# A change to a kernel

A Trainium2 kernel in raw Bass. Each change is traced through the code before it is run; then its result is given, and at the end why.

## The inputs

The reference program's inputs, by name, type and shape:

~~~text
x: float32 [2, 1024, 256]
ctx_1024: float32 [2, 64, 256]
L0_xattn_Wq: float32 [256, 256]
L0_xattn_bq: float32 [256]
L0_xattn_Wk: float32 [256, 256]
L0_xattn_bk: float32 [256]
L0_xattn_Wv: float32 [256, 256]
L0_xattn_bv: float32 [256]
L0_ffn_Wq: float32 [256, 512]
L0_ffn_Wkv: float32 [256, 1024]
L0_ffn_Ws: float32 [256, 8]
L0_ffn_Wo: float32 [8, 64, 256]
L0_ffn_bo: float32 [8, 256]
~~~

## The kernel

This version passes the check below. Parts that the changes do not touch are left out, as marked.

~~~python
from contextlib import ExitStack
import concourse.bass as bass
from concourse import mybir
P = 128
F32 = mybir.dt.float32
F32R = mybir.dt.float32r
ALU = mybir.AluOpType
ACT = mybir.ActivationFunctionType
AX = mybir.AxisListType
LN_EPS = 1e-5
TOP_K = 3
def build(nc, x, ctx_in, wq1, bq1, wk1, bk1, wv1, bv1, wq2, wkv2, ws2, wo2, bo2, out):
    B, T, C = x.shape
    KEYS = ctx_in.shape[1]
    H, DH, _ = wo2.shape
    HD = H * DH
    CC = C // P
    NT = T // P
    G = B * NT
    U = B * H
    SCALE = float(DH) ** -0.5
    HALF = 512
    NH = T // HALF
    ONES = DH
    VLO = DH + 2
    VW = 2 * DH + 2
    NPH = 4
    LAG = 2
    FIRST_MAX, GATES_AT = 6, 7
    ACT_NORMS = 12
    BIAS_AT = 10
    WEIGH_AT = 1
    WL = 16
    WR = T // WL
    assert B == 2 and C == CC * P and B * KEYS == P and 2 * DH == P and U * NT == P and NT == 8
    base_d = nc.dram_tensor("base_d", (P, G, C), F32, kind="Internal").ap()
    v_d = nc.dram_tensor("v_d", (B, H, P, NT * DH), F32, kind="Internal").ap()
    gate_d = nc.dram_tensor("gate_d", (3, P, P), F32, kind="Internal").ap()
    weight_d = nc.dram_tensor("weight_d", (B, T), F32, kind="Internal").ap()
    with ExitStack() as top:
        sem_names = {}
        def sem(name):
            sem_names[name] = top.enter_context(nc.semaphore(name))
            return sem_names[name]
        def sb(name, shape, dt=F32, stack=top):
            return stack.enter_context(nc.sbuf_tensor(name, shape, dt))
# ... lines 47 to 64 left out
        weight = sb("weight", [WR, WL])
        def overlay(*stages):
            widest, got = 0, []
            for named in stages:
                size = sum(w * 4 for _, w in ((n, _width(s)) for n, s, _ in named))
                widest = max(widest, size)
                with ExitStack() as own:
                    got.append([sb(n, s, d, own) for n, s, d in named])
            sb(f"room{len(rooms)}", [P, widest // 4])
            rooms.append(widest)
            return got
        def _width(shape):
            n = 1
            for s in shape[1:]:
                n *= s
            return n
        rooms = []
        (wv_raw, wv_hi, wv_lo), stacks1 = overlay(
            [("wv_raw", [P, CC, HD], F32), ("wv_hi", [P, CC, HD], F32R), ("wv_lo", [P, CC, HD], F32R)],
            [(f"{n}1", [P, T], F32R) for n in ("kk", "qq", "k1", "qm")])
        kk, qq, k1, qm = zip(stacks0, stacks1)
        (xT_hi, xT_lo), (wo_raw, wo_hi, wo_lo, base0) = overlay(
            [("xT_hi", [P, CC, B * T], F32R), ("xT_lo", [P, CC, B * T], F32R)],
            [("wo_raw", [P, H, C], F32), ("wo_hi", [P, H, C], F32R), ("wo_lo", [P, H, C], F32R),
             ("base0", [P, NT, C], F32)])
        (x_sb, xn, xnT, logits, gate_st), (o_st,) = overlay(
            [("x_sb", [P, G, C], F32), ("xn", [P, G, C], F32), ("xnT", [P, CC, B * T], F32),
             ("logits", [2 * H, B * T], F32), ("gate_st", [P, B * T], F32R)],
            [("o_st", [P, B, H, T], F32R)])
        (ctx_sb, ctxT, wk_sb, wv_sb, wq_sb, wkT, wvT, kT1, foldT, fold_b, v1, prob1, probT,
         bk_sb, bq_sb, bq_col, bv_sb, bo_raw, bo_hi, bo_lo, shift,
         stats, mean_var, rstd, mx1, sum1, rsum1, g_exp, g_sig, g_rank, g_unit, g_hi, g_lo, g_unitT, before), \
            (prob, prob_hi, prob_lo, num, wide, o_hi), (base1,) = overlay(
            [("ctx_sb", [P, C], F32), ("ctxT", [P, CC, P], F32), ("wk_sb", [P, CC, C], F32),
             ("wv_sb", [P, CC, C], F32), ("wq_sb", [P, CC, C], F32), ("wkT", [P, CC, C], F32),
             ("wvT", [P, CC, C], F32), ("kT1", [P, CC, P], F32), ("foldT", [P, CC, P], F32),
             ("fold_b", [1, P], F32), ("v1", [P, B, 2, C], F32),
             ("prob1", [P, B, NT * KEYS], F32), ("probT", [P, B, NT * KEYS], F32), ("bk_sb", [1, C], F32),
             ("bq_sb", [1, C], F32), ("bq_col", [P, CC], F32), ("bv_sb", [1, C], F32), ("bo_raw", [P, C], F32), ("bo_hi", [P, C], F32R),
             ("bo_lo", [P, C], F32R),
             ("shift", [P, G], F32),
             ("stats", [P, G, 6], F32), ("mean_var", [P, G, 2], F32), ("rstd", [P, G], F32),
             ("mx1", [P, G], F32), ("sum1", [P, G], F32), ("rsum1", [P, G], F32),
             ("g_exp", [P, G, H], F32), ("g_sig", [P, G, H], F32), ("g_rank", [P, G, H], F32),
             ("g_unit", [P, P], F32), ("g_hi", [P, P], F32R), ("g_lo", [P, P], F32R),
             ("g_unitT", [P, 3, P], F32), ("before", [P, H, H], F32)],
            [("prob", [P, 2, T], F32), ("prob_hi", [P, NPH, T], F32R),
             ("prob_lo", [P, 2, T], F32R), ("num", [DH + 1, T], F32), ("wide", [DH, T], F32),
             ("o_hi", [DH, T], F32R)],
            [("base1", [P, NT, C], F32)])
        STAGES = 4
        v_stage = xnT[:, :, :].rearrange("p c n -> p (c n)").rearrange("p (s h t d) -> p s h t d", s=STAGES, h=H, t=2)
        psS = top.enter_context(nc.psum_tensor("psS", [P, 2, T], F32))
        psM = top.enter_context(nc.psum_tensor("psM", [P, T], F32))
        psO = top.enter_context(nc.psum_tensor("psO", [P, T], F32))
        def bank(n):
            return psS[:, n // 2, (n % 2) * HALF:(n % 2 + 1) * HALF]
        def pair_bank(g):
            r = g // 2 % 4
            whole = bank(2 + r) if r < 2 else psO[:, (r - 2) * HALF:(r - 1) * HALF]
            return whole[:, g % 2 * C:(g % 2 + 1) * C]
        def final_half(g):
            if g < NT:
                return psM[:, (g % 2) * HALF:(g % 2) * HALF + C]
            banks = (bank(0), bank(1), bank(2), bank(3), psO[:, 0:HALF], psO[:, HALF:2 * HALF], psM[:, 0:HALF], psM[:, HALF:2 * HALF])
            return banks[g - NT][:, 0:C]
# ... lines 131 to 188 left out
        wqk_split = sem("wqk_split")
        qk_done = sem("qk_done")
        qk_hi_kept = sem("qk_hi_kept")
        qk_lo_kept = sem("qk_lo_kept")
# ... lines 193 to 195 left out
        rest_set = [sem(f"rest_set{b}") for b in range(B)]
        v_fetched = sem("v_fetched")
        v_split = sem("v_split")
        max_scores = sem("max_scores")
        max_found = sem("max_found")
        max_turned = sem("max_turned")
        max_split = sem("max_split")
        max_set = sem("max_set")
        scores_done = sem("scores_done")
        exp_done = sem("exp_done")
        hi_done = sem("hi_done")
        lo_done = sem("lo_done")
        pv_done = sem("pv_done")
        num_kept = sem("num_kept")
        den_moved = sem("den_moved")
        gate_fetched = sem("gate_fetched")
        rden_done = sem("rden_done")
        weight_done = sem("weight_done")
        weight_stored = sem("weight_stored")
        wide_fetched = sem("wide_fetched")
        out_split = sem("out_split")
        o_set = sem("o_set")
        last_o_set = sem("last_o_set")
        wo_landed = sem("wo_landed")
        wo_split = sem("wo_split")
        base_fetched = sem("base_fetched")
        proj_done = sem("proj_done")
        final_done = sem("final_done")
        out_stored = sem("out_stored")
        x_tiles = x.rearrange("b (t p) c -> p (b t) c", p=P)
        out_tiles = out.rearrange("b (t p) c -> p (b t) c", p=P)
        wq_heads = wq2.rearrange("(cc p) n -> p cc n", p=P)
        wkv_heads = wkv2.rearrange("(cc p) n -> p cc n", p=P)
        gate_rows = gate_d[0].rearrange("r (a i) -> (r a) i", i=WL)
        def unit(h, b):
            return B * h + b
        block = top.enter_context(nc.Block())
        @block.sync
        def _(sp):
            for i in range(4):
                w = G // 4
                sp.dma_start(x_sb[:, i * w:(i + 1) * w, :], x_tiles[:, i * w:(i + 1) * w, :]).then_inc(x_in[i], 16)
                if i == 0:
                    sp.dma_start(ctx_sb[:, :], ctx_in.rearrange("b k c -> (b k) c")).then_inc(ctx_landed, 16)
                    for w_sb, w_in in ((wk_sb, wk1), (wv_sb, wv1), (wq_sb, wq1)):
                        sp.dma_start(w_sb[:, :, :], w_in.rearrange("(dd p) c -> p dd c", p=P)).then_inc(ctx_landed, 16)
                    for b_sb, b_in in ((bk_sb, bk1), (bq_sb, bq1), (bv_sb, bv1)):
                        sp.dma_start(b_sb[:, :], b_in.rearrange("(a c) -> a c", a=1)).then_inc(ctx_landed, 16)
            sp.dma_start(ws_raw[:, :, :], ws2.rearrange("(cc p) h -> p cc h", p=P)).then_inc(small_landed, 16)
# ... lines 245 to 248 left out
            def fetch_wqk(h):
                if not (isinstance(h, int) and h == 0):
                    sp.wait_ge(wqk_split, 2 * h)
                sp.dma_start(wqk_raw[:, :, 0:DH], wq_heads[:, :, bass.ds(h * DH, DH)]).then_inc(wqk_landed, 16)
                sp.dma_start(wqk_raw[:, :, DH:2 * DH], wkv_heads[:, :, bass.ds(h * DH, DH)]).then_inc(wqk_landed, 16)
            def stack_pairs(v, b):
                if isinstance(v, int) and v < B:
                    if v == 1:
                        sp.wait_ge(v_done, G)
                    sp.wait_ge(qk_lo_kept, v + 1)
                else:
                    sp.wait_ge(stacks_free, v - 1)
                hi, lo = qk_hi[b], qk_lo[b]
                for dst, src in ((kk[b][0:DH, :], hi[DH:P, :]), (kk[b][DH:P, :], hi[DH:P, :]),
                                 (qq[b][0:DH, :], hi[0:DH, :]), (qq[b][DH:P, :], lo[0:DH, :])):
                    sp.dma_start(dst.bitcast(F32), src.bitcast(F32)).then_inc(pairs_set, 16)
            def stack_rest(b, first=False):
                if first:
                    sp.wait_ge(stacks_cleared[b], 1)
                for dst, src in ((k1[b][0:DH, :], qk_lo[b][DH:P, :]), (qm[b][0:DH, :], qk_hi[b][0:DH, :])):
                    sp.dma_start(dst.bitcast(F32), src.bitcast(F32)).then_inc(rest_set[b], 16)
            def fetch_v(v, h, b):
                if not (isinstance(v, int) and v == 0):
                    sp.wait_ge(v_split, 2 * v)
                sp.dma_start(v_raw[:, :, :], v_d[b, bass.ds(h, 1)].rearrange("a p (t d) -> p (a t) d", d=DH)).then_inc(v_fetched, 16)
            def set_max(v, b):
                sp.wait_ge(max_split, 2 * (v + 1))
                for part in range(2):
                    sp.dma_start(qm[b][DH + part:DH + part + 1, :].bitcast(F32).rearrange("a (t p) -> a t p", p=P),
                                 neg_max[:, part, :].bitcast(F32)).then_inc(max_set, 16)
            def weigh(w, b):
                first = isinstance(w, int) and w == 0
                if not first:
                    sp.wait_ge(weight_done, w)
                sp.dma_start(gate[:, :], gate_rows[bass.ds(w * WR, WR), :]).then_inc(gate_fetched, 16)
                sp.wait_ge(num_kept, w + 1)
                sp.dma_start(den[:, :], num[DH:DH + 1, :].rearrange("a (t p) -> a t p", p=WL)).then_inc(den_moved, 16)
                sp.wait_ge(weight_done, w + 1)
                sp.dma_start(weight_d[b].rearrange("(t p) -> t p", p=WL), weight[:, :]).then_inc(weight_stored, 16)
                sp.wait_ge(weight_stored, 16 * (w + 1))
                sp.dma_start(wide[:, :], weight_d[b:b + 1, :].broadcast_to([DH, T])).then_inc(wide_fetched, 16)
            fetch_wqk(0)
            fetch_wqk(1)
# ... lines 292 to 296 left out
            sp.wait_ge(bo_split, 3)
            for part, row in enumerate((0, 32)):
                sp.dma_start(gate_st[row:row + H, :].bitcast(F32),
                             gate_d[1 + part].rearrange("(h g) i -> h (g i)", h=H)).then_inc(gates_back, 16)
            set_max(0, 0)
            stack_pairs(1, 1)
# ... lines 303 to 305 left out
            sp.wait_ge(base_done, NT)
            sp.dma_start(base_d, x_sb[:, :, :]).then_inc(base_stored, 16)
            def head(h, first=False, last=False, ahead=True):
                for b in range(B):
                    u = unit(h, b)
                    if not (last and b == B - 1):
                        stack_rest((b + 1) % B, first and b == 0)
                        fetch_v(u + 1, h + (b + 1) // B, (b + 1) % B)
                    if b == 0 and ahead:
                        fetch_wqk(h + 2)
                    if not (first and b == 0):
                        weigh(u - 1, (b + 1) % B)
                    if not last:
                        stack_pairs(u + 2, b)
                    if not (last and b == B - 1):
                        set_max(u + 1, (b + 1) % B)
            head(0, first=True)
            with sp.Fori(1, H - 2) as h:
                head(h)
            head(H - 2, ahead=False)
            head(H - 1, last=True, ahead=False)
            sp.wait_ge(qk_done, U)
            for part in range(2):
                sp.dma_start(wo_raw[part * DH:(part + 1) * DH, :, :], wo2.rearrange("h d c -> d h c")).then_inc(wo_landed, 16)
            sp.dma_start(base0[:, :, :], base_d[:, 0:NT, :]).then_inc(base_fetched, 16)
            sp.wait_ge(lo_done, NT * U)
            sp.dma_start(base1[:, :, :], base_d[:, NT:G, :]).then_inc(base_fetched, 16)
            weigh(U - 1, (U - 1) % B)
            sp.wait_ge(out_split, 3 * U)
            for part, src in enumerate((o_hi, num)):
                sp.dma_start(o_st[part * DH:(part + 1) * DH, B - 1, H - 1, :].bitcast(F32), src[0:DH, :].bitcast(F32)).then_inc(last_o_set, 16)
            for g in range(G):
                sp.wait_ge(final_done, g + 1)
                sp.dma_start(out_tiles[:, g, :], (base0, base1)[g // NT][:, g % NT, :]).then_inc(out_stored, 16)
            sp.wait_ge(out_stored, 16 * G)
        @block.gpsimd
        def _(pool):
            nc.gpsimd.memset(ident[:, :], 0.0).then_inc(consts_set, 1)
            nc.gpsimd.memset(ones_row[:, :], 1.0).then_inc(consts_done, 1)
            nc.gpsimd.memset(before[:, :, :], 1.0).then_inc(consts_set, 1)
            nc.gpsimd.memset(zero[:, :], 0.0).then_inc(consts_set, 1)
            pool.wait_ge(consts_set, 3)
            nc.gpsimd.affine_select(out=ident[:, :], in_=ident[:, :], compare_op=ALU.not_equal, fill=1.0,
                                    base=0, pattern=[[-1, P]], channel_multiplier=1).then_inc(consts_done, 1)
            nc.gpsimd.affine_select(out=before[:, :, :], in_=before[:, :, :], compare_op=ALU.is_gt, fill=0.0,
                                    base=0, pattern=[[1, H], [-1, H]], channel_multiplier=0).then_inc(consts_done, 1)
            for b in range(B):
                last = nc.gpsimd.memset(v_st[b][:, :, ONES:ONES + 2].bitcast(F32), 1.0)
            last.then_inc(consts_done, 1)
            def round_to(dst, src):
                return nc.gpsimd.tensor_tensor(dst, src, zero[:, :].unsqueeze(2).broadcast_to(src.shape), ALU.add)
            def split_wqk(h):
                pool.wait_ge(wqk_landed, 32 * (h + 1))
                if not (isinstance(h, int) and h == 0):
                    pool.wait_ge(qk_done, B * h)
                round_to(wqk_hi[:, :, :], wqk_raw[:, :, :]).then_inc(wqk_split, 1)
                pool.wait_ge(wqk_split, 2 * h + 1)
                nc.gpsimd.tensor_tensor(wqk_lo[:, :, :], wqk_raw[:, :, :], wqk_hi[:, :, :], ALU.subtract).then_inc(wqk_split, 1)
            def split_v(v, b):
                pool.wait_ge(v_fetched, 16 * (v + 1))
                if not (isinstance(v, int) and v < B):
                    pool.wait_ge(pv_done, NT * (v - 1))
                round_to(v_st[b][:, :, 0:DH], v_raw[:, :, :]).then_inc(v_split, 1)
                pool.wait_ge(v_split, 2 * v + 1)
                nc.gpsimd.tensor_tensor(v_st[b][:, :, VLO:VLO + DH], v_raw[:, :, :], v_st[b][:, :, 0:DH],
                                        ALU.subtract).then_inc(v_split, 1)
            def finish(w, h, b):
                pool.wait_ge(wide_fetched, 16 * (w + 1))
                if not (isinstance(w, int) and w == 0):
                    pool.wait_ge(o_set, 32 * w)
                nc.gpsimd.tensor_tensor(o_hi[:, :], num[0:DH, :], wide[:, :], ALU.mult).then_inc(out_split, 1)
                pool.wait_ge(out_split, 3 * w + 1)
                nc.gpsimd.tensor_tensor(num[0:DH, :], num[0:DH, :], wide[:, :], ALU.mult).then_inc(out_split, 1)
                pool.wait_ge(out_split, 3 * w + 2)
                nc.gpsimd.tensor_tensor(num[0:DH, :], num[0:DH, :], o_hi[:, :], ALU.subtract).then_inc(out_split, 1)
                if isinstance(w, int) and w == 0:
                    pool.wait_ge(base_stored, 16)
                pool.wait_ge(out_split, 3 * w + 3)
                for part, src in enumerate((o_hi, num)):
                    pool.dma_start(o_st[part * DH:(part + 1) * DH, b, bass.ds(h, 1), :].bitcast(F32).rearrange("p a t -> p (a t)"),
                                   src[0:DH, :].bitcast(F32)).then_inc(o_set, 16)
            def store_v(r):
                pool.wait_ge(v_kept, 2 * r + 2)
                b, t = divmod(2 * r, NT)
                pool.dma_start(v_d[b, :, :, t * DH:(t + 2) * DH].rearrange("h p n -> p h n"),
                               v_stage[:, r % STAGES].rearrange("p h t d -> p h (t d)")).then_inc(v_stored[r % STAGES], 16)
            nc.gpsimd.memset(bo_raw[:, :], 0.0).then_inc(bo_cleared, 1)
            split_wqk(0)
            pool.wait_ge(small_landed, 48)
            nc.gpsimd.tensor_tensor(ws_parts[:, :, 0, :], ws_raw[:, :, :], zero[:, :].unsqueeze(2).broadcast_to([P, CC, H]),
                                    ALU.add).then_inc(ws_split, 1)
            pool.wait_ge(ws_split, 1)
            nc.gpsimd.tensor_tensor(ws_parts[:, :, 1, :], ws_raw[:, :, :], ws_parts[:, :, 0, :], ALU.subtract).then_inc(ws_split, 1)
            pool.wait_ge(wv_landed, 16)
            round_to(wv_hi[:, :, :], wv_raw[:, :, :]).then_inc(wv_split, 1)
            pool.wait_ge(wv_split, 1)
            nc.gpsimd.tensor_tensor(wv_lo[:, :, :], wv_raw[:, :, :], wv_hi[:, :, :], ALU.subtract).then_inc(wv_split, 1)
            nc.gpsimd.tensor_copy(bo_hi[:, :], bo_raw[:, :]).then_inc(bo_split, 1)
            pool.wait_ge(bo_split, 1)
            nc.gpsimd.tensor_tensor(bo_lo[:, :], bo_raw[:, :], bo_hi[:, :], ALU.subtract).then_inc(bo_split, 1)
            nc.gpsimd.memset(gate_st[:, :].bitcast(F32), 0.0).then_inc(bo_split, 1)
            split_wqk(1)
            for r in range(G // 2):
                store_v(r)
            pool.wait_ge(v_done, G)
            pool.wait_ge(wqk_split, 4)
            nc.gpsimd.memset(k1[1][DH:P, :].bitcast(F32), 1.0)
            nc.gpsimd.memset(qm[1][DH:P, :].bitcast(F32), 0.0).then_inc(stacks_cleared[1], 1)
            pool.wait_ge(stacks_cleared[1], 1)
            split_v(0, 0)
            def head(h, first=False, last=False, ahead=True):
                for b in range(B):
                    u = unit(h, b)
                    if b == B - 1 and ahead:
                        split_wqk(h + 2)
                    if not (last and b == B - 1):
                        split_v(u + 1, (b + 1) % B)
                    if not (first and b == 0):
                        finish(u - 1, h if b else h - 1, (b + 1) % B)
            head(0, first=True)
            with pool.Fori(1, H - 2) as h:
                head(h)
            head(H - 2, ahead=False)
            head(H - 1, last=True, ahead=False)
        @block.scalar
        def _(act):
            act.wait_ge(ctx_turned, 1)
            act.copy(ctxT[:, :, :], psO[:, 0:C]).then_inc(ctx_kept, 1)
            act.copy(wkT[:, :, :], psO[:, HALF:HALF + CC * C]).then_inc(ctx_kept, 1)
            act.copy(wvT[:, :, :], psM[:, 0:CC * C]).then_inc(ctx_kept, 1)
            def std(n):
                act.wait_ge(eps_added, n + 1)
                part = rstd[:, (n % B) * NT:(n % B + 1) * NT]
                act.activation(part, part, ACT.Sqrt).then_inc(std_done, 1)
            std(0)
            std(1)
            act.wait_ge(kv1_done, 1)
            act.copy(kT1[:, :, :], psO[:, 0:C]).then_inc(kv1_kept, 1)
            act.copy(bq_col[:, :], psM[:, HALF:HALF + CC]).then_inc(kv1_kept, 1)
            act.wait_ge(v1_cleared, 1)
            for b in range(B):
# ... lines 447 to 449 left out
            def norm_half(n):
                act.wait_ge(shift_done, n - B + 1)
                for g in range(n % B * NT, NT if n == B else ACT_NORMS):
                    act.activation(xn[:, g, :], x_sb[:, g, :], ACT.Identity, bias=shift[:, g:g + 1],
                                   scale=rstd[:, g:g + 1]).then_inc(xn2_done, 1)
            def keep_xnT(k):
                act.wait_ge(xn_turned, k + 1)
                act.copy(xnT[:, :, 2 * k * P:(2 * k + 2) * P].rearrange("p c (g q) -> p g c q", q=P),
                         bank(k % 4).rearrange("p (g c q) -> p g c q", g=2, c=CC)).then_inc(xnT_kept, 1)
            def keep_xT_hi(k):
                act.wait_ge(xn_turned, G // 2 + k + 1)
                act.copy(xT_hi[:, :, 2 * k * P:(2 * k + 2) * P].rearrange("p c (g q) -> p g c q", q=P),
                         bank(k % 4).rearrange("p (g c q) -> p g c q", g=2, c=CC)).then_inc(xT_hi_kept, 1)
            for k in range(2):
                keep_xnT(k)
            act.wait_ge(fold_done, 1)
            act.copy(foldT[:, :, :], psM[:, 0:C]).then_inc(fold_kept, 1)
            act.copy(fold_b[:, :], psM[0:1, HALF:HALF + P]).then_inc(fold_kept, 1)
            for k in range(2, G // 2):
                keep_xnT(k)
            for b in range(B):
                act.wait_ge(sub1_done, b + 1)
                act.activation(prob1[:, b, :], prob1[:, b, :], ACT.Exp).then_inc(exp1_done, 1)
                act.wait_ge(prob1_turned, b + 1)
                act.copy(probT[:, b, :], bank(b)).then_inc(probT_kept, 1)
            def keep_qk_hi(z, b, src=psM):
                act.wait_ge(qk_done, z + 1)
                act.copy(qk_hi[b][:, :], src[:, :]).then_inc(qk_hi_kept, 1)
            std(2)
            norm_half(2)
# ... lines 480 to 487 left out
            for c in range(4):
                act.wait_ge(logits_done, c + 1)
                act.copy(logits[:, c * HALF:(c + 1) * HALF], psM[0:2 * H, (c % 2) * HALF:(c % 2 + 1) * HALF]).then_inc(logits_kept, 1)
            act.wait_ge(logits_summed, 1)
            act.activation(g_exp[:, :, :], g_rank[:, :, :], ACT.Exp, scale=-1.0).then_inc(gate_exp, 1)
            for g in range(G):
                act.wait_ge(v_done, g + 1)
                r = g // 2
                if g % 2 == 0 and r >= STAGES:
                    act.wait_ge(v_stored[r % STAGES], 16 * (r // STAGES))
                act.copy(v_stage[:, r % STAGES, :, g % 2, :], bank(g % 4).rearrange("p (h d) -> p h d", d=DH)).then_inc(v_kept, 1)
                if g == GATES_AT:
                    act.wait_ge(gate_turned, 1)
                    act.copy(g_unitT[:, :, :], psO[:, HALF:HALF + 3 * P]).then_inc(gate_row, 1)
            def keep_num(w):
                act.wait_ge(pv_done, NT * (w + 1))
                if not (isinstance(w, int) and w == 0):
                    act.wait_ge(out_split, 3 * w)
                    act.wait_ge(den_moved, 16 * w)
                    act.wait_ge(o_set, 32 * w)
                act.copy(num[:, :], psO[0:DH + 1, :]).then_inc(num_kept, 1)
            def head(h, first=False, last=False):
                for b in range(B):
                    u = unit(h, b)
                    if not last:
                        keep_qk_hi(u + 2, b)
                    for t in range(NT):
                        act.wait_ge(scores_done, NT * u + t + 1)
                        if not (first and b == 0 and t < 2):
                            act.wait_ge(lo_done, NT * u + t - 1)
                        act.activation(prob[:, t % 2, :], psS[:, t % 2, :], ACT.Exp, scale=SCALE).then_inc(exp_done, 1)
                        act.wait_ge(exp_done, NT * u + t + 1)
                        if not (first and b == 0 and t < NPH):
                            act.wait_ge(pv_done, NT * u + t - NPH + 1)
                        act.copy(prob_hi[:, t % NPH, :], prob[:, t % 2, :]).then_inc(hi_done, 1)
                        if t == 0 and not (first and b == 0):
                            keep_num(u - 1)
            head(0, first=True)
            with act.Fori(1, H - 2) as h:
                head(h)
            head(H - 2)
            head(H - 1, last=True)
            keep_num(U - 1)
            act.wait_ge(wo_landed, 32)
            act.copy(wo_hi[:, :, :], wo_raw[:, :, :]).then_inc(wo_split, 1)
        @block.vector
        def _(dve):
            def norm_stats(n):
                for g in range(n % B * NT, (n % B + 1) * NT):
                    if n < B and g % 4 == 0:
                        dve.wait_ge(x_in[g // 4], 16)
                    if n >= B:
                        dve.wait_ge(x1_done, G * (n % B) // B + g % NT + 1)
                    dve.bn_stats(stats[:, g, :], x_sb[:, g, :]).then_inc(stats_done, 1)
                for g in range(n % B * NT, (n % B + 1) * NT):
                    dve.wait_ge(stats_done, NT * n + g % NT + 1)
                    dve.bn_aggr(mean_var[:, g, :], stats[:, g, :]).then_inc(var_done, 1)
                half = slice(n % B * NT, (n % B + 1) * NT)
                dve.wait_ge(var_done, NT * (n + 1))
                dve.tensor_scalar(rstd[:, half], mean_var[:, half, 1], LN_EPS, None, ALU.add).then_inc(eps_added, 1)
            def norm_half(n):
# ... lines 549 to 557 left out
                for g in range(n * NT if n < B else ACT_NORMS, (n % B + 1) * NT):
                    dve.tensor_scalar(xn[:, g, :], x_sb[:, g, :], mean_var[:, g, 0:1], rstd[:, g:g + 1],
                                      ALU.subtract, ALU.mult).then_inc(xn_done, 1)
            dve.memset(v1[:, :, :, :], 0.0).then_inc(v1_cleared, 1)
            norm_stats(0)
# ... lines 563 to 567 left out
            def weights1(b):
                half = slice(b * NT, (b + 1) * NT)
                dve.wait_ge(exp1_done, b + 1)
                dve.reduce_sum(sum1[:, half], prob1[:, b, :].rearrange("p (t k) -> p t k", k=KEYS), AX.X).then_inc(sum1_done, 1)
                dve.wait_ge(sum1_done, b + 1)
                dve.reciprocal(rsum1[:, half], sum1[:, half]).then_inc(rsum1_done, 1)
            def add_cross(b, tiles=range(NT)):
                dve.wait_ge(rsum1_done, b + 1)
                for g in (b * NT + t for t in tiles):
                    dve.wait_ge(out1_done, g // 2 + 1)
                    dve.scalar_tensor_tensor(out=x_sb[:, g, :], in0=pair_bank(g), scalar=rsum1[:, g:g + 1],
                                             in1=x_sb[:, g, :], op0=ALU.mult, op1=ALU.add).then_inc(x1_done, 1)
            def keep_xT_lo(k):
                dve.wait_ge(xT_hi_kept, k + 1)
                view = slice(2 * k * P, (2 * k + 2) * P)
                dve.tensor_tensor(xT_lo[:, :, view].rearrange("p c (g q) -> p g c q", q=P),
                                  bank(k % 4).rearrange("p (g c q) -> p g c q", g=2, c=CC),
                                  xT_hi[:, :, view].rearrange("p c (g q) -> p g c q", q=P),
                                  ALU.subtract).then_inc(xT_lo_kept, 1)
            for b in range(B):
                half = slice(b * NT, (b + 1) * NT)
# ... lines 589 to 592 left out
                dve.tensor_tensor(prob1[:, b, :].rearrange("p (t k) -> p t k", k=KEYS), scores1,
                                  mx1[:, half].unsqueeze(2).broadcast_to([P, NT, KEYS]), ALU.subtract).then_inc(sub1_done, 1)
                if b == 0:
                    weights1(0)
# ... lines 597 to 604 left out
            for k in range(G // 2):
                keep_xT_lo(k)
            def keep_qk_lo(z, b, src=psM):
                dve.wait_ge(qk_hi_kept, z + 1)
                dve.tensor_tensor(qk_lo[b][:, :], src[:, :], qk_hi[b][:, :], ALU.subtract).then_inc(qk_lo_kept, 1)
            keep_qk_lo(0, 0, psM)
            keep_qk_lo(1, 1, psO)
            def find_max(v, b, t):
                dve.wait_ge(max_scores, NT * v + t + 1)
                dve.reduce_max(row_max[:, b, t:t + 1], psM[:, :], AX.X).then_inc(max_found, 1)
            def split_max(v):
                dve.wait_ge(max_turned, v + 1)
                if not (isinstance(v, int) and v == 0):
                    dve.wait_ge(max_set, 32 * v)
                dve.tensor_scalar(neg_max[:, 0, :], psS[0:NT, 0, 0:P], -1.0, None, ALU.mult).then_inc(max_split, 1)
                dve.wait_ge(max_split, 2 * v + 1)
                dve.scalar_tensor_tensor(out=neg_max[:, 1, :], in0=psS[0:NT, 0, 0:P], scalar=-1.0, in1=neg_max[:, 0, :],
                                         op0=ALU.mult, op1=ALU.subtract).then_inc(max_split, 1)
            dve.wait_ge(logits_turned, 1)
            dve.reduce_sum(g_rank[:, :, :], psO[:, 0:2 * G * H].rearrange("p (g a h) -> p g h a", a=2, h=H), AX.X).then_inc(logits_summed, 1)
# ... lines 625 to 651 left out
            dve.wait_ge(gate_step, 10)
            dve.tensor_tensor(g_lo[:, :], g_unit[:, :], g_hi[:, :], ALU.subtract).then_inc(gate_step, 1)
            def add_bias(r):
                dve.wait_ge(bias_done, r + 1)
                two = x_sb[:, 2 * r:2 * r + 2, :]
                dve.tensor_tensor(two, psO[:, (r % 2) * HALF:(r % 2 + 1) * HALF].rearrange("p (g c) -> p g c", c=C),
                                  two, ALU.add).then_inc(base_done, 1)
            for g in range(FIRST_MAX, G):
                if g < FIRST_MAX + NT:
                    find_max(0, 0, g - FIRST_MAX)
                if g == FIRST_MAX + NT:
                    split_max(0)
                if g >= BIAS_AT:
                    add_bias(g - BIAS_AT)
            for r in range(G - BIAS_AT, G // 2):
                add_bias(r)
            def low_part(n, t):
                dve.wait_ge(hi_done, n + 1)
                if not (isinstance(n, int) and n < 2):
                    dve.wait_ge(pv_done, n - 1)
                dve.tensor_tensor(prob_lo[:, t % 2, :], prob[:, t % 2, :], prob_hi[:, t % NPH, :], ALU.subtract).then_inc(lo_done, 1)
            def weigh(w):
                dve.wait_ge(den_moved, 16 * (w + 1))
                dve.reciprocal(rden[:, :], den[:, :]).then_inc(rden_done, 1)
                dve.wait_ge(rden_done, w + 1)
                dve.wait_ge(gate_fetched, 16 * (w + 1))
                if not (isinstance(w, int) and w == 0):
                    dve.wait_ge(weight_stored, 16 * w)
                dve.tensor_tensor(weight[:, :], rden[:, :], gate[:, :], ALU.mult).then_inc(weight_done, 1)
            def head(h, first=False, last=False):
                for b in range(B):
                    u = unit(h, b)
                    more = not (last and b == B - 1)
                    if not (first and b == 0):
                        split_max(u)
                        low_part(NT * u - 1, NT - 1)
                    if not last:
                        keep_qk_lo(u + 2, b)
                    for t in range(NT):
                        if more:
                            find_max(u + 1, (b + 1) % B, t)
                        if t < NT - 1:
                            low_part(NT * u + t, t)
                        if t == WEIGH_AT and not (first and b == 0):
                            weigh(u - 1)
            head(0, first=True)
            with dve.Fori(1, H - 2) as h:
                head(h)
            head(H - 2)
            head(H - 1, last=True)
            low_part(NT * U - 1, NT - 1)
            dve.wait_ge(wo_split, 1)
            dve.tensor_tensor(wo_lo[:, :, :], wo_raw[:, :, :], wo_hi[:, :, :], ALU.subtract).then_inc(wo_split, 1)
            weigh(U - 1)
            def finish_tile(g):
                dve.wait_ge(proj_done, g + 1)
                base = (base0, base1)[g // NT]
                src = final_half(g)
                dve.tensor_tensor(base[:, g % NT, :], src, base[:, g % NT, :], ALU.add).then_inc(final_done, 1)
            dve.wait_ge(base_fetched, 32)
            for g in range(NT // 2):
                finish_tile(g)
            dve.wait_ge(wide_fetched, 16 * U)
            dve.tensor_tensor(o_hi[:, :], num[0:DH, :], wide[:, :], ALU.mult).then_inc(out_split, 1)
            dve.tensor_tensor(num[0:DH, :], num[0:DH, :], wide[:, :], ALU.mult).then_inc(out_split, 1)
            dve.wait_ge(out_split, 3 * U - 1)
            dve.tensor_tensor(num[0:DH, :], num[0:DH, :], o_hi[:, :], ALU.subtract).then_inc(out_split, 1)
            for g in range(NT // 2, G):
                finish_tile(g)
        @block.tensor
        def _(pe):
# ... lines 723 to 776 left out
            def turn_prob(b):
                pe.wait_ge(exp1_done, b + 1)
                for pair in range(NT // 2):
                    mm = pe.transpose(bank(b)[:, pair * P:(pair + 1) * P], prob1[:, b, pair * P:(pair + 1) * P], ident[:, :])
                mm.then_inc(prob1_turned, 1)
# ... lines 782 to 797 left out
            def out1(b):
                for g in range(b * NT, (b + 1) * NT, 2):
                    if g >= 8:
                        pe.wait_ge(x1_done, g - 6)
                    t = g % NT
                    for odd in range(2):
                        mm = pe.matmul(pair_bank(g + odd), probT[:, b, t // 2 * P:(t // 2 + 1) * P], v1[:, b, odd, :],
                                       start=True, stop=True)
                    mm.then_inc(out1_done, 1)
# ... lines 807 to 813 left out
            def project(z, b, dst=psM):
                for n, (w, xT) in enumerate(((wqk_hi, xT_hi), (wqk_hi, xT_lo), (wqk_lo, xT_hi))):
                    for cc in range(CC):
                        for half in range(NH):
                            mm = pe.matmul(dst[:, half * HALF:(half + 1) * HALF], w[:, cc, :],
                                           xT[:, cc, b * T + half * HALF:b * T + (half + 1) * HALF],
                                           start=(n == 0 and cc == 0), stop=(n == 2 and cc == CC - 1))
                mm.then_inc(qk_done, 1)
            def max_tile(v, b, t):
                for half in range(NH):
                    mm = pe.matmul(psM[:, half * HALF:(half + 1) * HALF], qq[b][:, t * P:(t + 1) * P],
                                   kk[b][:, half * HALF:(half + 1) * HALF], start=True, stop=True)
                mm.then_inc(max_scores, 1)
            def turn_max(v, b):
                pe.wait_ge(max_found, NT * (v + 1))
                if not (isinstance(v, int) and v == 0):
                    pe.wait_ge(exp_done, NT * v - 1)
                pe.transpose(psS[0:NT, 0, 0:P], row_max[:, b, :], ident[:, :]).then_inc(max_turned, 1)
# ... lines 832 to 847 left out
            def gate_bias(r):
                if r == 0:
                    pe.wait_ge(gates_back, 32)
                    pe.wait_ge(bo_split, 2)
                if r >= 2:
                    pe.wait_ge(base_done, r - 1)
                for g in (2 * r, 2 * r + 1):
                    dst = psO[:, (r % 2) * HALF + g % 2 * C:(r % 2) * HALF + (g % 2 + 1) * C]
                    for w in (bo_hi, bo_lo):
                        mm = pe.matmul(dst, gate_st[:, g * P:(g + 1) * P], w[:, :], start=(w is bo_hi), stop=(w is bo_lo))
                mm.then_inc(bias_done, 1)
# ... lines 859 to 895 left out
            def score_pairs(u, b, t, first):
                if not (first and t < 2):
                    pe.wait_ge(exp_done, NT * u + t - 1)
                for half in range(NH):
                    pe.matmul(psS[:, t % 2, half * HALF:(half + 1) * HALF], kk[b][:, t * P:(t + 1) * P],
                              qq[b][:, half * HALF:(half + 1) * HALF], start=True, stop=False)
            def score_rest(u, b, t):
                if t == 0:
                    pe.wait_ge(max_set, 32 * (u + 1))
                for half in range(NH):
                    mm = pe.matmul(psS[:, t % 2, half * HALF:(half + 1) * HALF], k1[b][:, t * P:(t + 1) * P],
                                   qm[b][:, half * HALF:(half + 1) * HALF], start=False, stop=True)
                mm.then_inc(scores_done, 1)
            def pv_tile(w, b, t, between=None):
                if t == 0:
                    pe.wait_ge(v_split, 2 * (w + 1))
                    if isinstance(w, int) and w == 0:
                        pe.wait_ge(base_done, NT)
                    else:
                        pe.wait_ge(num_kept, w)
                pe.wait_ge(lo_done, NT * w + t + 1)
                hi, lo = prob_hi[:, t % NPH, :], prob_lo[:, t % 2, :]
                with_ones, v_lo = v_st[b][:, t, 0:DH + 2], v_st[b][:, t, VLO:VLO + DH]
                for half in range(NH):
                    mm = pe.matmul(psO[0:DH + 2, half * HALF:(half + 1) * HALF], with_ones,
                                   hi[:, half * HALF:(half + 1) * HALF], start=(t == 0), stop=False)
                    if t == NT - 1 - LAG and half == 0:
                        mm.then_inc(stacks_free, 1)
                for half in range(NH):
                    pe.matmul(psO[0:DH, half * HALF:(half + 1) * HALF], v_lo,
                              hi[:, half * HALF:(half + 1) * HALF], start=False, stop=False)
                if between:
                    between()
                for half in range(NH):
                    mm = pe.matmul(psO[0:DH + 2, half * HALF:(half + 1) * HALF], with_ones,
                                   lo[:, half * HALF:(half + 1) * HALF], start=False, stop=(t == NT - 1))
                mm.then_inc(pv_done, 1)
            def head(h, first=False, last=False):
                for b in range(B):
                    u = unit(h, b)
                    more = not (last and b == B - 1)
                    def next_max(m):
                        if not more:
                            return
                        if m == 0:
                            pe.wait_ge(pairs_set, 64 * (u + 2))
                            if last:
                                pe.wait_ge(qk_lo_kept, U)
                            else:
                                pe.wait_ge(qk_lo_kept, u + 3)
                        else:
                            pe.wait_ge(max_found, NT * (u + 1) + m)
                        max_tile(u + 1, (b + 1) % B, m)
                    before_it = not (first and b == 0)
                    if before_it:
                        pv_tile(u - 1, (b + 1) % B, NT - LAG, lambda: turn_max(u, b))
                    pe.wait_ge(rest_set[b], 32 * (h + 1))
                    if not last:
                        if b == 0:
                            pe.wait_ge(wqk_split, 2 * (h + 2))
                        project(u + 2, b)
                    pe.wait_ge(max_split, 2 * (u + 1))
                    score_pairs(u, b, 0, first and b == 0)
                    if before_it:
                        pv_tile(u - 1, (b + 1) % B, NT - 1, lambda: score_rest(u, b, 0))
                    else:
                        score_rest(u, b, 0)
                    next_max(0)
                    for t in range(1, NT):
                        score_pairs(u, b, t, first and b == 0)
                        score_rest(u, b, t)
                        if t == LAG:
                            next_max(1)
                        if t >= LAG:
                            pv_tile(u, b, t - LAG, lambda: next_max(t))
# ... lines 971 to 977 left out
            def project_out(g, heads):
                b, t = divmod(g, NT)
                for h in heads:
                    for w in (wo_hi, wo_lo):
                        mm = pe.matmul(final_half(g), o_st[:, b, h, t * P:(t + 1) * P], w[:, h, :],
                                       start=(h == 0 and w is wo_hi), stop=(h == H - 1 and w is wo_lo))
                return mm
            pe.wait_ge(wo_split, 2)
            pe.wait_ge(o_set, 32 * (U - 1))
            for g in range(NT):
                if g >= 2:
                    pe.wait_ge(final_done, g - 1)
                project_out(g, range(H)).then_inc(proj_done, 1)
            pe.wait_ge(num_kept, U)
            pe.wait_ge(final_done, NT)
            for g in range(NT, G):
                project_out(g, range(H - 1))
# ... lines 995 to 997 left out
_INS = ['x', 'ctx_1024', 'L0_xattn_Wq', 'L0_xattn_bq', 'L0_xattn_Wk', 'L0_xattn_bk', 'L0_xattn_Wv',
        'L0_xattn_bv', 'L0_ffn_Wq', 'L0_ffn_Wkv', 'L0_ffn_Ws', 'L0_ffn_Wo', 'L0_ffn_bo']
def kernel(**inputs):
# ... lines 1001 to 1006 left out
    for name in _INS:
        a = _np.ascontiguousarray(inputs[name])
        arrays[f"in_{name}_dram"] = a
        args.append(nc.dram_tensor(f"in_{name}_dram", a.shape, _mybir.dt.from_np(a.dtype), kind="ExternalInput").ap())
    shape = inputs['x'].shape
    args.append(nc.dram_tensor("out_0_dram", shape, _mybir.dt.from_np(_np.dtype("float32")), kind="ExternalOutput").ap())
# ... lines 1013 to 1016 left out
~~~

## The check

Each version is built for the chip and then run in the instruction-level simulator with its race detector on. The run must end, and the outputs must be finite and agree with the reference within bounds. A version can fail by a data race, a semaphore race, a deadlock, NaN or inf, wrong values, a read of memory that it has not written, or a refusal by the build. The simulator fills memory that was never written with NaN and refuses most reads of bytes that still belong to an earlier tile.

## Change 1, to the kernel above

~~~diff
--- before.py
+++ after.py
@@ -205,6 +205,7 @@
         exp_done = sem("exp_done")
         hi_done = sem("hi_done")
         lo_done = sem("lo_done")
+        lo1_done = sem("lo1_done")
         pv_done = sem("pv_done")
         num_kept = sem("num_kept")
         den_moved = sem("den_moved")
@@ -229,6 +230,11 @@
         gate_rows = gate_d[0].rearrange("r (a i) -> (r a) i", i=WL)
         def unit(h, b):
             return B * h + b
+        def wait_lo(eng, u, t):
+            if t == 1:
+                eng.wait_ge(lo1_done, u + 1)
+            else:
+                eng.wait_ge(lo_done, (NT - 1) * u + (t + 1 if t < 1 else t))
         block = top.enter_context(nc.Block())
         @block.sync
         def _(sp):
@@ -384,6 +390,11 @@
                 for part, src in enumerate((o_hi, num)):
                     pool.dma_start(o_st[part * DH:(part + 1) * DH, b, bass.ds(h, 1), :].bitcast(F32).rearrange("p a t -> p (a t)"),
                                    src[0:DH, :].bitcast(F32)).then_inc(o_set, 16)
+            def low_part(u):
+                pool.wait_ge(hi_done, NT * u + 2)
+                if not (isinstance(u, int) and u == 0):
+                    pool.wait_ge(pv_done, NT * u)
+                nc.gpsimd.tensor_tensor(prob_lo[:, 1, :], prob[:, 1, :], prob_hi[:, 1, :], ALU.subtract).then_inc(lo1_done, 1)
             def store_v(r):
                 pool.wait_ge(v_kept, 2 * r + 2)
                 b, t = divmod(2 * r, NT)
@@ -420,6 +431,7 @@
                         split_wqk(h + 2)
                     if not (last and b == B - 1):
                         split_v(u + 1, (b + 1) % B)
+                    low_part(u)
                     if not (first and b == 0):
                         finish(u - 1, h if b else h - 1, (b + 1) % B)
             head(0, first=True)
@@ -514,7 +526,7 @@
                     for t in range(NT):
                         act.wait_ge(scores_done, NT * u + t + 1)
                         if not (first and b == 0 and t < 2):
-                            act.wait_ge(lo_done, NT * u + t - 1)
+                            wait_lo(act, u, t - 2)
                         act.activation(prob[:, t % 2, :], psS[:, t % 2, :], ACT.Exp, scale=SCALE).then_inc(exp_done, 1)
                         act.wait_ge(exp_done, NT * u + t + 1)
                         if not (first and b == 0 and t < NPH):
@@ -690,7 +702,7 @@
                     for t in range(NT):
                         if more:
                             find_max(u + 1, (b + 1) % B, t)
-                        if t < NT - 1:
+                        if t != 1 and t < NT - 1:
                             low_part(NT * u + t, t)
                         if t == WEIGH_AT and not (first and b == 0):
                             weigh(u - 1)
@@ -913,7 +925,7 @@
                         pe.wait_ge(base_done, NT)
                     else:
                         pe.wait_ge(num_kept, w)
-                pe.wait_ge(lo_done, NT * w + t + 1)
+                wait_lo(pe, w, t)
                 hi, lo = prob_hi[:, t % NPH, :], prob_lo[:, t % 2, :]
                 with_ones, v_lo = v_st[b][:, t, 0:DH + 2], v_st[b][:, t, VLO:VLO + DH]
                 for half in range(NH):
~~~

### Trace

1. The diff, hunk by hunk.
 - Hunk 1 adds a semaphore `lo1_done`.
 - Hunk 2 adds `wait_lo(eng, u, t)`: `lo1_done >= u + 1` for t == 1, otherwise `lo_done >= (NT - 1) * u + (t + 1 if t < 1 else t)`.
 - Hunk 3 adds a Pool `low_part(u)`, which reads `prob[:, 1, :]` and `prob_hi[:, 1, :]`, writes `prob_lo[:, 1, :]` and increments `lo1_done`.
 - Hunk 4 calls it once per unit in Pool's `head`, after `split_v` and before `finish`.
 - Hunk 5 replaces the ScalarE wait before the Exp with `wait_lo(act, u, t - 2)`.
 - Hunk 6 makes VectorE skip t == 1.
 - Hunk 7 replaces the TensorE wait in `pv_tile` with `wait_lo(pe, w, t)`.

2. Constants. `U * NT == P` with NT == 8 gives U = 16, so H = 8 with B = 2. Before the change, VectorE made 8 increments of `lo_done` per unit, 128 in all. Now it makes them for t = 0, 2, 3, 4, 5, 6 inside a unit, plus tile 7 at the start of the next unit (or by `low_part(NT * U - 1, NT - 1)` after the heads). That is 7 per unit and 112 in all. `lo1_done` gets one per unit, 16 in all.

3. Is the formula in `wait_lo` right for ScalarE? Unit u, t = 0 passes -2 and waits for 7u - 1, which is tile 6 of unit u-1: 7(u-1) + 6 = 7u - 1. At t = 1 it passes -1 and waits for 7u, tile 7 of unit u-1. At t = 2 it passes 0 and waits for 7u + 1, tile 0. At t = 3 it waits for `lo1_done >= u + 1`. At t = 4 it passes 2 and waits for 7u + 2, tile 2, the second increment of the unit. At t = 7 it passes 5 and waits for 7u + 5, tile 5. Each matches the reader of the `prob` slot about to be rewritten.

4. And for TensorE? `pv_tile(w, b, 0)` waits for 7w + 1, `pv_tile(w, b, 1)` for `lo1_done >= w + 1`, and `pv_tile(w, b, 7)` for 7w + 7. All agree with the increments in step 2.

5. Can Pool's write of `prob_lo` slot 1 meet an earlier read? Slot 1 was last read by the matmuls of tile 7 of unit u-1, whose `pv_done` count is 8u, and Pool has `pool.wait_ge(pv_done, NT * u)`. For u = 0 nothing earlier used the slot in these heads. The next writer is VectorE at tile 3, n = 8u + 3, which waits for `pv_done >= 8u + 2`, meaning tile 1's matmuls are done; those waited for `lo1_done`. Ordered both ways.

6. Do Pool's inputs hold? `hi_done >= 8u + 2` covers the copy into `prob_hi` slot 1, which itself followed the Exp into `prob` slot 1. `prob` slot 1 is rewritten at t = 3 behind `lo1_done >= u + 1`. `prob_hi` slot 1 is rewritten at t = 5 behind `pv_done >= 8u + 2`, after tile 1's matmuls and hence after Pool's read. No unordered access here.

7. Is the operation legal on Pool? All three operands are in SBUF; the Trainium skill (PSUM) bars GpSimd only from PSUM. The operands all start at partition 0 and each core works on its own 16 partitions. The dtype mix, F32 minus F32R into F32R, is that of `wqk_lo` and `wv_lo` on the same engine.

8. Does the new Pool call make a cycle inside the heads? Pool in unit u runs `split_wqk(h + 2)` at b == 1, `split_v(u + 1)`, `low_part(u)`, `finish(u - 1)`. `split_wqk` needs `qk_done >= 2(h + 2)`, which `project(u + 2, b)` reaches before the scores of unit u. `split_v(u + 1)` needs `pv_done >= 8u`, reached while unit u's tile 0 is being scored. `low_part(u)` needs ScalarE's t = 1. Between t = 0 and t = 1 ScalarE runs `keep_num(u - 1)`, which needs `out_split >= 3(u - 1)` and `o_set >= 32(u - 1)`, both from `finish(u - 2)` in Pool's previous unit. TensorE's tile 1 scores need `pairs_set` and `max_set` from the previous unit's sync work. Nothing there waits for `finish(u - 1)`, so the heads advance. For u = 0 and u = 15 the same order holds, and the call to `low_part(u)` has no condition, so it covers the last unit too.

9. Are there other readers of `lo_done` whose count was not converted? The printed code has one, in the sync program after the heads: `sp.wait_ge(lo_done, NT * U)`, ahead of the fetch of `base1`. No hunk touches it. It asks for 8 * 16 = 128. By step 2 the counter stops at 112, and Pool's increments go to `lo1_done`, so the missing 16 never arrive.

10. Following that: the sync queue stops at this wait. Behind it are `sp.dma_start(base1[:, :, :], ...)`, `weigh(U - 1, ...)` and the output stores. VectorE's own tail runs `weigh(U - 1)`, which waits for `den_moved >= 16 * 16`; that increment comes from sync's last `weigh`, so VectorE stops. TensorE's projection of the first tiles starts, then waits on `final_done`, which only VectorE's `finish_tile` raises. ScalarE may finish, but sync, VectorE and TensorE do not. No output tile is stored.

11. Could something else fail before? `lo1_done` increments are serialised by `pv_done >= 8u`, and both its waits use `u + 1`, met only by Pool's (u + 1)th increment, so no ambiguous wait appears there. Lines 971 to 977 are left out; they lie in the TensorE program, which could not supply VectorE's or Pool's increments in the printed scheme.

12. Weighing: the new Pool subtraction is ordered with its neighbours, and the converted waits count correctly. The remaining `NT * U` wait asks for 128 from a counter that ends at 112, on every schedule. The forecast is a run that never ends, with sync held before the `base1` fetch.

Verdict before the run: it deadlocks (chance of passing: 2 in 100).

### Result

The version deadlocked.

~~~text
DeadlockException: Deadlock detected!
simulate(): machine quiescent with 41 timeline(s) still parked — deadlock:
  core 0 I-2078: parked on SemWait { wait: SyncWait { sync_type: semaphore, id: 188, ant_name: Some("den_moved"), wait_mode: sem_ge_imm, wait_value: Some(256), wait_reg: None }, receive_overhead_ns: 7 }
  core 0 I-308: parked on SemWait { wait: SyncWait { sync_type: semaphore, id: 184, ant_name: Some("lo_done"), wait_mode: sem_ge_imm, wait_value: Some(128), wait_reg: None }, receive_overhead_ns: 0 }
  core 0 I-3794: parked on SemWait { wait: SyncWait { sync_type: semaphore, id: 201, ant_name: Some("final_done"), wait_mode: sem_ge_imm, wait_value: Some(1), wait_reg: None }, receive_overhead_ns: 29 }
~~~

## Trying a fix

Step 9 found this fault: I-308 is parked on `lo_done` for 128, sync's `NT * U`, while VectorE now supplies 112. `den_moved` at 256 is VectorE's `weigh(U - 1)`, and `final_done` at 1 is TensorE's tile g == 2, both downstream. The wait must ask for 112.

~~~diff
--- before.py
+++ after.py
@@ -335,5 +335,5 @@
                 sp.dma_start(wo_raw[part * DH:(part + 1) * DH, :, :], wo2.rearrange("h d c -> d h c")).then_inc(wo_landed, 16)
             sp.dma_start(base0[:, :, :], base_d[:, 0:NT, :]).then_inc(base_fetched, 16)
-            sp.wait_ge(lo_done, NT * U)
+            sp.wait_ge(lo_done, (NT - 1) * U)
             sp.dma_start(base1[:, :, :], base_d[:, NT:G, :]).then_inc(base_fetched, 16)
             weigh(U - 1, (U - 1) % B)
~~~

The 112th increment is the last tile's subtraction, so sync proceeds to fetch `base1` over `prob`. Pool's last read of `prob` is covered too: that subtraction waits for `pv_done >= 126`, whose tile 1 matmuls waited for `lo1_done >= 16`. The risk is a race in the tail that the deadlock hid, or a stale count in left-out lines, likely small since the heads completed. Chance of passing: 93 in 100.

The patched version passed the check.

The run confirms that asking for 112 ends the deadlock and that no race appears in the tail; the patched version was not run on a chip. The patch cures the fault: the `base1` fetch still follows the last `lo_done` increment, and no order is added. It gives up no part of the change. No other printed wait needs mending. The forecast's remark on left-out lines was a guess, and the patch does not rest on it.

## Why change 1 failed

The rule is counting: a `>=` wait needs that many increments, and the code decides it. Before the change VectorE made every increment of `lo_done`, so the total matched and the wait kept the fetch of `base1` behind the last read of `prob`, whose bytes it takes over. A chip would hang as well (not run); the Trainium skill's page on debugging hangs names unsatisfiable semaphore waits as a cause.

The trace in hindsight. The forecast was right. Step 9 decided it, with step 2's count, and step 10's chain matches the printed waits. The result agrees with step 8: the heads advanced to the tail. Step 11 mentions left-out lines but rests nothing on them. The deadlocked run stopped before the `base1` fetch, so it did not test whether that fetch is ordered behind Pool's new subtraction; the patched version keeps that `low_part(u)` call and passed with the race detector on.

To carry over. When a change moves some increments of a counting semaphore to a new one, recount the total and check every wait on the old name in every engine's program, including the tail after the loops.
